# A change to a kernel

A Trainium2 kernel in Tile for eight cores. Each change is traced through the code before it is run; then its result is given, and at the end why.

## The inputs

From the reference program:

~~~python
kernel_name = 'mk_seq_preln_d1_jaxref_r8_eccf03'
~~~

The reference program's inputs, by name, type and shape, before any split over the cores:

~~~text
L0_attn_hidden_states: bfloat16 [1, 1024, 512]
L0_attn_qkv_w: bfloat16 [12288, 512]
L0_attn_out_w: bfloat16 [512, 4096]
L0_attn_gate_w: bfloat16 [4096, 512]
L0_attn_norm_w: bfloat16 [4096]
L0_ffn_W_gate: bfloat16 [512, 8]
L0_ffn_b_gate: bfloat16 [8]
L0_ffn_W_e: bfloat16 [8, 512, 512]
L0_ffn_b_e: bfloat16 [8, 512]
~~~

## The kernel

This version passes the check below.

~~~python
import numpy as np
import ml_dtypes
from concourse import mybir
import concourse.bass as bass
F32 = mybir.dt.float32
BF16 = mybir.dt.bfloat16
F16 = mybir.dt.float16
ACT = mybir.ActivationFunctionType
OP = mybir.AluOpType
ENG = mybir.EngineType
GROUPS = [list(range(8))]
AX = ("core_a", "core_b", "hbm")
H = 4
C = 128
NCH = 8
EPS = 1e-5
PF = 528
def input_shard_spec():
    return {
        "L0_attn_qkv_w": (AX, None),
        "L0_attn_out_w": (None, AX),
        "L0_attn_gate_w": (AX, None),
        "L0_attn_norm_w": (AX,),
    }
def _tables():
    heads = 32
    base = 1.0 / 2.0 ** (8.0 / heads)
    factor = 1.0 - 1 / (32 - 1 + 1e-05) + 1e-05
    slope = (base ** (np.arange(heads) + 1.0)) * factor
    i = np.arange(C)
    diff = i[None, :] - i[:, None]
    mask = np.where(diff[None] >= 0, np.exp(-slope[:, None, None] * np.maximum(diff, 0)[None]), 0.0)
    kdec = np.exp(-slope[:, None] * (C - 1 - i)[None])
    qdec = np.exp(-slope[:, None] * (i + 1)[None])
    bd = np.exp(-slope * C)
    tab = np.zeros((8, 128, H * C + 8), np.float32)
    qd = np.zeros((8, 128, H * C), np.float32)
    for r in range(8):
        hs = slice(r * H, r * H + H)
        tab[r, :, : H * C] = mask[hs].transpose(1, 0, 2).reshape(128, H * C)
        tab[r, :, H * C : H * C + H] = kdec[hs].T
        tab[r, :, H * C + H :] = bd[hs][None]
        qd[r] = qdec[hs].reshape(1, H * C)
    p = np.arange(128)
    selr = np.zeros((128, 2, 2, 16), np.float32)
    for c in range(2):
        selr[:, c, c, :] = p[:, None] % 16 == np.arange(16)[None]
    selr = selr.reshape(128, 2, 32)
    same = (p[:, None] % 32 == np.arange(32)[None]).astype(np.float32)
    cb = np.concatenate(
        [np.eye(128, dtype=np.float32), selr.reshape(128, 64), np.tile(selr, (1, 1, 4)).reshape(128, 256), same], 1)
    avg = 0.25 * (p[:, None] % 32 == p[None] % 32)
    m8 = 0.5 * (np.arange(8)[None] % 4 == (p // 32)[:, None])
    cf = np.concatenate([avg, m8, -avg], 1).astype(np.float32)
    return tab, qd.astype(ml_dtypes.bfloat16), cb.astype(ml_dtypes.bfloat16), cf
def kernel(tc, ins, outs):
    nc = tc.nc
    x = ins["L0_attn_hidden_states"]
    qkv_w, out_w = ins["L0_attn_qkv_w"], ins["L0_attn_out_w"]
    gate_w, norm_w = ins["L0_attn_gate_w"], ins["L0_attn_norm_w"]
    w_gate, b_gate = ins["L0_ffn_W_gate"], ins["L0_ffn_b_gate"]
    w_e, b_e = ins["L0_ffn_W_e"], ins["L0_ffn_b_e"]
    out = outs[0]
    tab_np, qd_np, cb_np, cf_np = _tables()
    tab_d = nc.inline_tensor(tab_np, name="dectab")
    qd_d = nc.inline_tensor(qd_np, name="qdectab")
    cb_d = nc.inline_tensor(cb_np, name="cbtab")
    cf_d = nc.inline_tensor(cf_np, name="cftab")
    with (
        tc.sbuf_pool(name="const", bufs=1) as cp,
        tc.sbuf_pool(name="work", bufs=2) as wp,
        tc.psum_pool(name="pp", bufs=2) as pp,
        tc.psum_pool(name="pa", bufs=1) as pa,
    ):
        cb = cp.tile([128, 480], BF16, name="cb")
        ident = cb[:, 0:128]
        selr = cb[:, 128:192].rearrange("p (c m) -> p c m", c=2)
        selr4 = cb[:, 192:448].rearrange("p (c m) -> p c m", c=2)
        same = cb[:, 448:480]
        cf = cp.tile([128, 264], F32, name="cf")
        avg, m8, navg = cf[:, 0:128], cf[:, 128:136], cf[:, 136:264]
        id16 = cp.tile([128, 128], F16, name="id16")
        xr = x[0].rearrange("(q c p) d -> q p c d", p=128, c=2)
        xt = [cp.tile([128, 2, 512], BF16, name=f"xt{q}") for q in range(4)]
        wn = [cp.tile([128, H, 512], BF16, name=f"wn{t}") for t in range(4)]
        own = cp.tile([128, 4, 512], BF16, name="own")
        qkv_r = qkv_w[:, :].rearrange("(h t d) k -> t d h k", t=3, d=128)
        nc.scalar.dma_start(out=cb[:, 0:128], in_=cb_d[:, 0:128])
        nc.sync.dma_start(out=xt[0][:, 0, :], in_=xr[0][:, 0, :])
        nc.sync.dma_start(out=wn[1][:, 0:2, :], in_=qkv_r[1][:, 0:2, :])
        nc.sync.dma_start(out=wn[1][:, 2:4, :], in_=qkv_r[1][:, 2:4, :])
        nc.scalar.dma_start(out=xt[0][:, 1, :], in_=xr[0][:, 1, :])
        nc.sync.dma_start(out=wn[0][:, 0:2, :], in_=qkv_r[0][:, 0:2, :])
        nc.sync.dma_start(out=wn[0][:, 2:4, :], in_=qkv_r[0][:, 2:4, :])
        nc.sync.dma_start(out=wn[2][:], in_=qkv_r[2])
        nc.sync.dma_start(out=wn[3][:], in_=gate_w[:, :].rearrange("(h d) k -> d h k", d=128))
        nc.sync.dma_start(out=xt[1][:], in_=xr[1])
        pid = nc.sync.partition_id()
        tab = cp.tile([128, H * C + 8], F32, name="tab")
        nc.sync.dma_start(out=tab[:], in_=tab_d[bass.ds(pid, 1), :, :].rearrange("r p f -> (r p) f"))
        nw = cp.tile([128, H], BF16, name="nw")
        with nc.allow_non_contiguous_dma(reason="512 norm weights"):
            nc.sync.dma_start(out=nw[:], in_=norm_w[:].rearrange("(h d) -> d h", d=128))
        nc.sync.dma_start(out=own[:], in_=out_w[:, :].rearrange("(b n) e -> n b e", n=128))
        qdt = cp.tile([128, H * C], BF16, name="qdt")
        nc.sync.dma_start(out=qdt[:], in_=qd_d[bass.ds(pid, 1), :, :].rearrange("r p f -> (r p) f"))
        for q in (2, 3):
            nc.sync.dma_start(out=xt[q][:], in_=xr[q])
        nc.sync.dma_start(out=cf[:], in_=cf_d[:, :])
        nc.sync.dma_start(out=cb[:, 128:480], in_=cb_d[:, 128:480])
        wg = cp.tile([128, 4, 8], BF16, name="wg")
        with nc.allow_non_contiguous_dma(reason="router weights"):
            nc.sync.dma_start(out=wg[:], in_=w_gate[:, :].rearrange("(k p) e -> p k e", p=128))
        bg = cp.tile([1, 8], BF16, name="bg")
        nc.sync.dma_start(out=bg[:], in_=b_gate[:].rearrange("(o e) -> o e", o=1))
        be = cp.tile([1, 8 * 512], BF16, name="be")
        nc.sync.dma_start(out=be[:], in_=b_e[:, :].rearrange("(o e) h -> o (e h)", o=1))
        xown = cp.tile([128, 4, 128], BF16, name="xown")
        xo = x[0].rearrange("(q c s t) (j f) -> s c j t q f", q=4, c=2, s=8, t=16, j=4)
        for j in range(4):
            for c in range(2):
                nc.sync.dma_start(
                    out=xown[j * 32 + c * 16 : j * 32 + c * 16 + 16, :, :],
                    in_=xo[bass.ds(pid, 1), c, j, :, :, :].rearrange("s t q f -> (s t) q f"),
                )
        we = []
        for e in range(8):
            t = cp.tile([128, 4, 512], BF16, name=f"we{e}")
            nc.sync.dma_start(out=t[:], in_=w_e[e].rearrange("(k p) h -> p k h", p=128))
            we.append(t)
        ones = cp.tile([128, 512], BF16, name="ones")
        nc.vector.memset(ones[:], 1.0)
        mhalf = cp.tile([128, 1], F32, name="mhalf")
        nc.vector.memset(mhalf[:], -0.5)
        eps2 = cp.tile([128, 2], F32, name="eps2")
        nc.vector.memset(eps2[:, 0:1], 0.0)
        nc.vector.memset(eps2[:, 1:2], EPS)
        nc.vector.tensor_copy(id16[:], ident)
        warm = cp.tile([128, 8], F32, name="warm")
        nc.scalar.activation(warm[:], ones[:, 0:8], ACT.Silu)
        wT = [cp.tile([128, 4, 512], BF16, name=f"wT{t}") for t in range(4)]
        owT = cp.tile([128, H, 512], F16, name="owT")
        xnT = [cp.tile([128, 4, 256], F16, name=f"xnT{q}") for q in range(4)]
        qT, kT, gt, vv = {}, {}, {}, {}
        part = [cp.tile([128, 2, PF], BF16, name=f"part{q}") for q in range(4)]
        recv = [cp.tile([128, 2, PF], BF16, name=f"recv{q}") for q in range(4)]
        gath = [cp.tile([32, 8, 512], BF16, name=f"gath{q}") for q in range(4)]
        for q in range(4):
            nc.gpsimd.memset(part[q][:, :, 512:PF], 0.0)
        nws = cp.tile([128, H], F32, name="nws")
        flip = [0]
        def evac(dst, src):
            flip[0] ^= 1
            if flip[0]:
                nc.vector.tensor_copy(dst, src)
            else:
                nc.scalar.copy(dst, src)
        def pow_rsqrt(dst):
            nc.gpsimd.tensor_tensor(dst, dst, mhalf[:], OP.pow)
        lnt = {}
        def keep_warm(n):
            ps = pa.tile([128, 512], F32, name="po")
            for _ in range(n):
                nc.tensor.matmul(ps[:], lhsT=ones[:, 0:128], rhs=ones[:], start=True, stop=True)
        def ln_a(q, c):
            st = wp.tile([128, 6], F32, name="st")
            mv = wp.tile([128, 2], F32, name=f"mv{c}")
            rs = wp.tile([128, 1], F32, name=f"rs{c}")
            nc.vector.bn_stats(st[:], xt[q][:, c, :])
            nc.vector.bn_aggr(mv[:], st[:])
            nc.vector.tensor_scalar(rs[:], mv[:, 1:2], EPS, None, OP.add)
            pow_rsqrt(rs[:])
            lnt[q, c] = mv, rs
        def ln_b(q, c):
            mv, rs = lnt[q, c]
            xn = wp.tile([128, 512], F16, name=f"xn{c}")
            nc.vector.tensor_scalar(xn[:], xt[q][:, c, :], mv[:, 0:1], rs[:], OP.subtract, OP.mult)
            lnt[q, c] = xn
        def tr_x(q, c, pool=pp, tag="proj"):
            ps = pool.tile([128, 4, 128], F16, name=tag)
            for k in range(4):
                nc.tensor.transpose(ps[:, k, :], lnt[q, c][:, k * 128 : (k + 1) * 128], id16[:])
            nc.vector.tensor_copy(xnT[q][:, :, c * 128 : (c + 1) * 128], ps[:])
        def tr_w(t, i, pool, tag, eng):
            ps = pool.tile([128, 4, 256], BF16, name=tag)
            for h in range(2):
                for k in range(4):
                    nc.tensor.transpose(
                        ps[:, k, h * 128 : (h + 1) * 128],
                        wn[t][:, 2 * i + h, k * 128 : (k + 1) * 128], ident)
            dst = wT[t][:, :, i * 256 : (i + 1) * 256]
            if eng:
                nc.scalar.copy(dst, ps[:])
            else:
                nc.vector.tensor_copy(dst, ps[:])
        def tr_o(h0):
            ps = pp.tile([128, 2, 512], BF16, name="proj")
            for h in range(2):
                for b in range(4):
                    nc.tensor.transpose(
                        ps[:, h, b * 128 : (b + 1) * 128],
                        own[:, b, (h0 + h) * 128 : (h0 + h + 1) * 128], ident)
            for h in range(2):
                nc.vector.tensor_scalar(owT[:, h0 + h, :], ps[:, h, :], nws[:, h0 + h : h0 + h + 1], None, OP.mult)
        def proj_t(q, t, i):
            ps = pp.tile([128, 2, 256], F32, name="proj")
            for h in range(2):
                for k in range(4):
                    nc.tensor.matmul(
                        ps[:, h, :], lhsT=wT[t][:, k, (2 * i + h) * 128 : (2 * i + h + 1) * 128],
                        rhs=xnT[q][:, k, :], start=(k == 0), stop=(k == 3))
            if t == 3:
                if i == 0:
                    gt[q] = wp.tile([128, H, 256], F32, name="gt")
                nc.scalar.activation(gt[q][:, 2 * i : 2 * i + 2, :], ps[:], ACT.Tanh, scale=0.5)
            else:
                d = (qT, kT)[t]
                if i == 0:
                    d[q] = wp.tile([128, H, 256], BF16, name=f"qk{t}")
                nc.scalar.activation(d[q][:, 2 * i : 2 * i + 2, :], ps[:], ACT.Silu)
        def proj_v(q, c):
            ps = pp.tile([128, 512], F32, name="proj")
            for k in range(4):
                nc.tensor.matmul(ps[:], lhsT=xnT[q][:, k, c * 128 : (c + 1) * 128],
                                 rhs=wT[2][:, k, :], start=(k == 0), stop=(k == 3))
            vv[q, c] = wp.tile([128, 512], BF16, name=f"vv{c}")
            nc.scalar.activation(vv[q, c][:], ps[:], ACT.Silu)
        kvs = {}
        T = {}
        mask = tab[:, 0 : H * C]
        def s1(c):
            q, o = c // 2, (c % 2) * 128
            sc = pa.tile([128, H, 128], F32, name="sc")
            for h in range(H):
                nc.tensor.matmul(sc[:, h, :], lhsT=kT[q][:, h, o : o + 128], rhs=qT[q][:, h, o : o + 128],
                                 start=True, stop=True)
            scT = wp.tile([128, H, 128], BF16, name="scT")
            nc.vector.tensor_tensor(scT[:].rearrange("p h i -> p (h i)"), sc[:].rearrange("p h i -> p (h i)"), mask, OP.mult)
            T["sc", c] = scT
            if c > 0:
                qd = wp.tile([128, H, 128], BF16, name="qd")
                nc.gpsimd.tensor_tensor(qd[:], qT[q][:, :, o : o + 128], qdt[:].rearrange("p (h i) -> p h i", h=H), OP.mult)
                T["qd", c] = qd
            if c < NCH - 1:
                kt = pa.tile([128, H, 128], BF16, name="kt")
                for h in range(H):
                    nc.tensor.transpose(kt[:, h, :], kT[q][:, h, o : o + 128], ident)
                kd = wp.tile([128, H, 128], BF16, name="kd")
                for h in range(H):
                    nc.scalar.mul(kd[:, h, :], kt[:, h, :], tab[:, H * C + h : H * C + h + 1])
                T["kd", c] = kd
        def s2(c):
            if c == NCH - 1:
                return
            v, kd = vv[c // 2, c % 2], T["kd", c]
            pk = pa.tile([128, H, 128], F32, name="pk")
            for h in range(H):
                nc.tensor.matmul(pk[:, h, :], lhsT=kd[:, h, :], rhs=v[:, h * 128 : (h + 1) * 128], start=True, stop=True)
            new = wp.tile([128, H, 128], BF16, name="kv", bufs=3)
            if c == 0:
                nc.vector.tensor_copy(new[:], pk[:])
            else:
                nc.vector.tensor_tensor(new[:], pk[:], T["od", c][:], OP.add)
            kvs[c + 1] = new
            if c + 1 < NCH - 1:
                od = wp.tile([128, H, 128], F32, name="od")
                nc.gpsimd.tensor_tensor(
                    od[:], new[:], tab[:, H * C + H : H * C + 2 * H].unsqueeze(2).to_broadcast([128, H, 128]), OP.mult)
                T["od", c + 1] = od
        def s3(c):
            q, o = c // 2, (c % 2) * 128
            v, scT, old = vv[q, c % 2], T["sc", c], kvs.get(c)
            at = pa.tile([128, H, 128], F32, name="at")
            for h in range(H):
                nc.tensor.matmul(at[:, h, :], lhsT=v[:, h * 128 : (h + 1) * 128], rhs=scT[:, h, :],
                                 start=True, stop=(old is None))
                if old is not None:
                    nc.tensor.matmul(at[:, h, :], lhsT=old[:, h, :], rhs=T["qd", c][:, h, :], start=False, stop=True)
            sq = wp.tile([128, H, 128], BF16, name="sq")
            nc.scalar.activation(sq[:], at[:], ACT.Square)
            g = wp.tile([128, H, 128], BF16, name="g")
            nc.vector.scalar_tensor_tensor(g[:], gt[q][:, :, o : o + 128], 1.0, at[:], OP.add, OP.mult)
            T["g", c], T["sq", c] = g, sq
        def s4(c):
            q = c // 2
            g, sq = T["g", c], T["sq", c]
            po = pa.tile([128, 512], F32, name="po")
            for h in range(H):
                nc.tensor.matmul(po[:], lhsT=g[:, h, :], rhs=owT[:, h, :], start=(h == 0), stop=(h == H - 1))
            ss = pa.tile([128, 1], F32, name="sm")
            for h in range(H):
                nc.tensor.matmul(ss[:], lhsT=sq[:, h, :], rhs=ones[:, 0:1], start=(h == 0), stop=(h == H - 1))
            p = part[q]
            nc.scalar.copy(p[:, c % 2, 0:512], po[:])
            nc.vector.tensor_copy(p[:, c % 2, 512:513], ss[:])
            nc.vector.tensor_tensor(p[:, c % 2, 513:514], ss[:], p[:, c % 2, 512:513], OP.subtract)
        def send(q):
            inc = cc.remote_dma_broadcast_einops(
                recv[q][:], part[q][:], remote_sem=cc.sems[q], rearrange="R (S t) c f -> S (R t) c f",
                sizes={"t": 16})
            cc.wait_inc(cc.sems[q], inc, acquire=[recv[q][:]])
        def m1a(q):
            r = recv[q]
            m1p = pa.tile([128, 132], F32, name="sm")
            o2, s2p = m1p[:, 0:128], m1p[:, 128:129]
            for c in range(2):
                for i in range(2):
                    nc.tensor.matmul(s2p, lhsT=selr4[:, c, :], rhs=r[:, c, 512 + i : 513 + i],
                                     start=(c + i == 0), stop=(c + i == 2))
            for c in range(2):
                for j in range(4):
                    nc.tensor.matmul(o2[32 * j : 32 * j + 32, :], lhsT=selr[:, c, :], rhs=r[:, c, j * 128 : (j + 1) * 128],
                                     start=(c == 0), stop=(c == 1), tile_position=(0, 32 * j))
            sv = wp.tile([128, 1], F32, name="sv")
            nc.vector.tensor_scalar(sv[:], s2p, 4096.0 * EPS, None, OP.add)
            pow_rsqrt(sv[:])
            T["o2", q], T["sv", q] = o2, sv
        def m1b(q):
            y = wp.tile([128, 128], F32, name="y")
            nc.vector.scalar_tensor_tensor(y[:], T["o2", q], T["sv", q][:], xown[:, q, :], OP.mult, OP.add)
            st = wp.tile([128, 6], F32, name="st2")
            nc.vector.bn_stats(st[:], y[:])
            mq = wp.tile([128, 2], F32, name="mq")
            nc.vector.bn_aggr(mq[:], st[:])
            nc.vector.scalar_tensor_tensor(mq[:, 1:2], mq[:, 0:1], mq[:, 0:1], mq[:, 1:2], OP.mult, OP.add)
            T["y", q], T["mq", q] = y, mq
        def m2a(q):
            mp = pa.tile([128, 4], F32, name="sm")
            nc.tensor.matmul(mp[:, 0:2], lhsT=avg, rhs=T["mq", q][:], start=True, stop=True)
            nc.tensor.matmul(mp[:, 2:3], lhsT=navg, rhs=T["mq", q][:, 0:1], start=True, stop=True)
            ms = wp.tile([128, 2], F32, name="ms")
            nc.vector.tensor_tensor(ms[:], mp[:, 0:2], eps2[:], OP.add)
            vr = wp.tile([128, 1], F32, name="vr")
            nc.vector.scalar_tensor_tensor(vr[:], mp[:, 2:3], ms[:, 0:1], ms[:, 1:2], OP.mult, OP.add)
            pow_rsqrt(vr[:])
            T["ms", q], T["vr", q] = ms, vr
        def m2b(q):
            yn = wp.tile([128, 128], F16, name="yn")
            nc.vector.tensor_scalar(yn[:], T["y", q][:], T["ms", q][:, 0:1], T["vr", q][:], OP.subtract, OP.mult)
            T["yn", q] = yn
        def m3(q):
            pt = pa.tile([128, 128], F16, name="kt")
            nc.tensor.transpose(pt[:], T["yn", q][:], id16[:])
            ynT = wp.tile([128, 4, 32], F16, name="ynT")
            nc.vector.tensor_copy(ynT[:].rearrange("p j t -> p (j t)"), pt[:])
            T["ynT", q] = ynT
        def m4z(q, g):
            z = pp.tile([128, 512], F32, name="proj")
            for i in range(4):
                e = 4 * g + i
                nc.tensor.matmul(z[32 * i : 32 * i + 32, :], lhsT=ones[0:1, 0:32], rhs=be[:, e * 512 : (e + 1) * 512],
                                 start=True, stop=False, tile_position=(0, 32 * i))
            T["z", q, g] = z
        def m4(q, g):
            ynT, z = T["ynT", q], T["z", q, g]
            for k in range(4):
                for i in range(4):
                    nc.tensor.matmul(z[32 * i : 32 * i + 32, :], lhsT=ynT[:, k, :], rhs=we[4 * g + i][:, k, :],
                                     start=False, stop=(k == 3), tile_position=(0, 32 * i))
            r = wp.tile([128, 512], BF16, name=f"r{g}")
            nc.scalar.activation(r[:], z[:], ACT.Relu)
            T["r", q, g] = r
        def m5(q):
            lg = pa.tile([128, 8], F32, name="sm")
            ynT = T["ynT", q]
            for i in range(4):
                nc.tensor.matmul(lg[32 * i : 32 * i + 32, :], lhsT=ones[0:1, 0:32], rhs=bg[:], start=True, stop=False,
                                 tile_position=(0, 32 * i))
            for k in range(4):
                for i in range(4):
                    nc.tensor.matmul(lg[32 * i : 32 * i + 32, :], lhsT=ynT[:, k, :], rhs=wg[:, k, :],
                                     start=False, stop=(k == 3), tile_position=(0, 32 * i))
            top = wp.tile([128, 8], F32, name="top")
            nc.vector.max(top[:], lg[:])
            ew = wp.tile([128, 8], F32, name="ew")
            nc.vector.scalar_tensor_tensor(ew[:], lg[:], top[:, 1:2], m8, OP.is_ge, OP.mult)
            w2 = wp.tile([128, 2], F32, name="w2")
            nc.vector.reduce_sum(w2[:], ew[:].rearrange("p (g e) -> p g e", g=2), axis=mybir.AxisListType.X)
            selw = wp.tile([128, 2, 32], BF16, name="selw")
            for g in range(2):
                nc.vector.tensor_scalar(selw[:, g, :], same, w2[:, g : g + 1], None, OP.mult)
            T["selw", q] = selw
        def m6(q):
            selw = T["selw", q]
            mo = pa.tile([128, 128], F32, name="po")
            for g in range(2):
                for j in range(4):
                    nc.tensor.matmul(mo[32 * j : 32 * j + 32, :], lhsT=selw[:, g, :], rhs=T["r", q, g][:, j * 128 : (j + 1) * 128],
                                     start=(g == 0), stop=(g == 1), tile_position=(0, 32 * j))
            yo = wp.tile([128, 128], BF16, name="yo")
            nc.vector.tensor_tensor(yo[:], mo[:], T["y", q][:], OP.add)
            inc = cc.remote_dma_broadcast_einops(
                gath[q][:], yo[:], remote_sem=cc.sems[4 + q], repeat="R (j p) f -> S p R (j f)", sizes={"p": 32})
            cc.wait_inc(cc.sems[4 + q], inc, acquire=[gath[q][:]])
            o_r = out[0].rearrange("(q c r t) d -> q c t r d", q=4, c=2, r=8)
            for c in range(2):
                (nc.sync, nc.scalar)[c].dma_start(out=o_r[q, c], in_=gath[q][c * 16 : (c + 1) * 16, :, :])
        def m4f(q):
            m4z(q, 0)
            m4(q, 0)
            m4z(q, 1)
            m4(q, 1)
        with (
            tc.collective(replica_groups=GROUPS, shared_outs=[t[:] for t in recv + gath], sems=8) as cc,
            tc.manual_schedule(engines={ENG.PE, ENG.Activation, ENG.DVE}),
        ):
            keep_warm(6)
            ln_a(0, 0)
            ln_a(0, 1)
            tr_w(1, 0, pp, "proj", 1)
            ln_b(0, 0)
            tr_w(1, 1, pp, "proj", 1)
            tr_x(0, 0, pa, "kt")
            ln_b(0, 1)
            tr_w(0, 0, pa, "sc", 1)
            tr_x(0, 1, pa, "at")
            proj_t(0, 1, 0)
            tr_w(0, 1, pa, "pk", 0)
            proj_t(0, 1, 1)
            tr_w(2, 0, pa, "sc", 0)
            proj_t(0, 0, 0)
            tr_w(2, 1, pa, "pk", 0)
            proj_t(0, 0, 1)
            nc.vector.tensor_scalar(nws[:], nw[:], 0.5 * 64.0, None, OP.mult)
            tr_w(3, 0, pa, "at", 0)
            proj_v(0, 0)
            tr_w(3, 1, pa, "po", 0)
            ln_a(1, 0)
            ln_a(1, 1)
            for q in range(4):
                a, b, n, p = 2 * q, 2 * q + 1, q + 1, q - 1
                s1(a)
                if q == 0:
                    tr_o(0)
                if q < 3:
                    proj_v(q, 1)
                s2(a)
                s1(b)
                if q == 2:
                    m6(0)
                if q < 3:
                    ln_b(n, 0)
                    ln_b(n, 1)
                if q > 0:
                    m1a(p)
                proj_t(q, 3, 0)
                if q == 0:
                    tr_o(2)
                proj_t(q, 3, 1)
                if q < 3:
                    tr_x(n, 0)
                    tr_x(n, 1)
                s2(b)
                if q > 0:
                    m1b(p)
                s3(a)
                if q < 3:
                    proj_t(n, 1, 0)
                else:
                    proj_v(q, 1)
                if q > 0:
                    m2a(p)
                s3(b)
                s4(a)
                if q > 0:
                    m2b(p)
                if q < 3:
                    proj_t(n, 1, 1)
                s4(b)
                send(q)
                if q > 0:
                    m3(p)
                if q < 2:
                    ln_a(q + 2, 0)
                    ln_a(q + 2, 1)
                if q < 3:
                    proj_t(n, 0, 0)
                    proj_t(n, 0, 1)
                    proj_v(n, 0)
                if q == 1:
                    m4f(0)
                    m5(0)
            m4f(1)
            m5(1)
            m1a(3)
            m4z(2, 0)
            m4(2, 0)
            m6(1)
            m1b(3)
            m4z(2, 1)
            m4(2, 1)
            m2a(3)
            m5(2)
            m4z(3, 0)
            m4z(3, 1)
            m2b(3)
            m6(2)
            m3(3)
            m4(3, 0)
            m5(3)
            m4(3, 1)
            m6(3)
~~~

## The check

Each version is built for the chip and then run in the instruction-level simulator with its race detector on. The run must end, and the outputs must be finite and agree with the reference within bounds. A version can fail by a data race, a semaphore race, a deadlock, NaN or inf, wrong values, a read of memory that it has not written, or a refusal by the build. The simulator fills memory that was never written with NaN and refuses most reads of bytes that still belong to an earlier tile. Tile gives a tile its slot at its first write; tiles of one tag take their slots in the order in which the code first writes them, while other ready work may be reordered; a deadlock over slots is found when the kernel is built.

## Change 1, to the kernel above

~~~diff
--- before.py
+++ after.py
@@ -51,7 +51,7 @@
         [np.eye(128, dtype=np.float32), selr.reshape(128, 64), np.tile(selr, (1, 1, 4)).reshape(128, 256), same], 1)
     avg = 0.25 * (p[:, None] % 32 == p[None] % 32)
     m8 = 0.5 * (np.arange(8)[None] % 4 == (p // 32)[:, None])
-    cf = np.concatenate([avg, m8, -avg], 1).astype(np.float32)
+    cf = np.concatenate([avg, m8], 1).astype(np.float32)
     return tab, qd.astype(ml_dtypes.bfloat16), cb.astype(ml_dtypes.bfloat16), cf
 def kernel(tc, ins, outs):
     nc = tc.nc
@@ -77,8 +77,8 @@
         selr = cb[:, 128:192].rearrange("p (c m) -> p c m", c=2)
         selr4 = cb[:, 192:448].rearrange("p (c m) -> p c m", c=2)
         same = cb[:, 448:480]
-        cf = cp.tile([128, 264], F32, name="cf")
-        avg, m8, navg = cf[:, 0:128], cf[:, 128:136], cf[:, 136:264]
+        cf = cp.tile([128, 136], F32, name="cf")
+        avg, m8 = cf[:, 0:128], cf[:, 128:136]
         id16 = cp.tile([128, 128], F16, name="id16")
         xr = x[0].rearrange("(q c p) d -> q p c d", p=128, c=2)
         xt = [cp.tile([128, 2, 512], BF16, name=f"xt{q}") for q in range(4)]
@@ -201,7 +201,7 @@
                         ps[:, h, b * 128 : (b + 1) * 128],
                         own[:, b, (h0 + h) * 128 : (h0 + h + 1) * 128], ident)
             for h in range(2):
-                nc.vector.tensor_scalar(owT[:, h0 + h, :], ps[:, h, :], nws[:, h0 + h : h0 + h + 1], None, OP.mult)
+                nc.scalar.mul(owT[:, h0 + h, :], ps[:, h, :], nws[:, h0 + h : h0 + h + 1])
         def proj_t(q, t, i):
             ps = pp.tile([128, 2, 256], F32, name="proj")
             for h in range(2):
@@ -276,15 +276,15 @@
                                  start=True, stop=(old is None))
                 if old is not None:
                     nc.tensor.matmul(at[:, h, :], lhsT=old[:, h, :], rhs=T["qd", c][:, h, :], start=False, stop=True)
+            g = wp.tile([128, H, 128], BF16, name="g")
+            nc.vector.scalar_tensor_tensor(g[:], gt[q][:, :, o : o + 128], 1.0, at[:], OP.add, OP.mult)
             sq = wp.tile([128, H, 128], BF16, name="sq")
             nc.scalar.activation(sq[:], at[:], ACT.Square)
-            g = wp.tile([128, H, 128], BF16, name="g")
-            nc.vector.scalar_tensor_tensor(g[:], gt[q][:, :, o : o + 128], 1.0, at[:], OP.add, OP.mult)
             T["g", c], T["sq", c] = g, sq
-        def s4(c):
+        def s4(c, tag="po"):
             q = c // 2
             g, sq = T["g", c], T["sq", c]
-            po = pa.tile([128, 512], F32, name="po")
+            po = pa.tile([128, 512], F32, name=tag)
             for h in range(H):
                 nc.tensor.matmul(po[:], lhsT=g[:, h, :], rhs=owT[:, h, :], start=(h == 0), stop=(h == H - 1))
             ss = pa.tile([128, 1], F32, name="sm")
@@ -327,11 +327,10 @@
         def m2a(q):
             mp = pa.tile([128, 4], F32, name="sm")
             nc.tensor.matmul(mp[:, 0:2], lhsT=avg, rhs=T["mq", q][:], start=True, stop=True)
-            nc.tensor.matmul(mp[:, 2:3], lhsT=navg, rhs=T["mq", q][:, 0:1], start=True, stop=True)
             ms = wp.tile([128, 2], F32, name="ms")
             nc.vector.tensor_tensor(ms[:], mp[:, 0:2], eps2[:], OP.add)
             vr = wp.tile([128, 1], F32, name="vr")
-            nc.vector.scalar_tensor_tensor(vr[:], mp[:, 2:3], ms[:, 0:1], ms[:, 1:2], OP.mult, OP.add)
+            nc.vector.scalar_tensor_tensor(vr[:], ms[:, 0:1], ms[:, 0:1], ms[:, 1:2], OP.mult, OP.subtract, reverse1=True)
             pow_rsqrt(vr[:])
             T["ms", q], T["vr", q] = ms, vr
         def m2b(q):
@@ -351,12 +350,14 @@
                 nc.tensor.matmul(z[32 * i : 32 * i + 32, :], lhsT=ones[0:1, 0:32], rhs=be[:, e * 512 : (e + 1) * 512],
                                  start=True, stop=False, tile_position=(0, 32 * i))
             T["z", q, g] = z
-        def m4(q, g):
+        def m4(q, g, ks=(0, 1, 2, 3)):
             ynT, z = T["ynT", q], T["z", q, g]
-            for k in range(4):
+            for k in ks:
                 for i in range(4):
                     nc.tensor.matmul(z[32 * i : 32 * i + 32, :], lhsT=ynT[:, k, :], rhs=we[4 * g + i][:, k, :],
                                      start=False, stop=(k == 3), tile_position=(0, 32 * i))
+            if 3 not in ks:
+                return
             r = wp.tile([128, 512], BF16, name=f"r{g}")
             nc.scalar.activation(r[:], z[:], ACT.Relu)
             T["r", q, g] = r
@@ -409,13 +410,13 @@
             ln_a(0, 1)
             tr_w(1, 0, pp, "proj", 1)
             ln_b(0, 0)
+            ln_b(0, 1)
+            tr_x(0, 0, pa, "kt")
             tr_w(1, 1, pp, "proj", 1)
-            tr_x(0, 0, pa, "kt")
-            ln_b(0, 1)
-            tr_w(0, 0, pa, "sc", 1)
             tr_x(0, 1, pa, "at")
+            tr_w(0, 0, pa, "sc", 0)
             proj_t(0, 1, 0)
-            tr_w(0, 1, pa, "pk", 0)
+            tr_w(0, 1, pa, "pk", 1)
             proj_t(0, 1, 1)
             tr_w(2, 0, pa, "sc", 0)
             proj_t(0, 0, 0)
@@ -425,15 +426,17 @@
             tr_w(3, 0, pa, "at", 0)
             proj_v(0, 0)
             tr_w(3, 1, pa, "po", 0)
-            ln_a(1, 0)
-            ln_a(1, 1)
             for q in range(4):
                 a, b, n, p = 2 * q, 2 * q + 1, q + 1, q - 1
                 s1(a)
                 if q == 0:
                     tr_o(0)
+                    ln_a(1, 0)
+                    ln_a(1, 1)
                 if q < 3:
                     proj_v(q, 1)
+                else:
+                    proj_t(q, 3, 0)
                 s2(a)
                 s1(b)
                 if q == 2:
@@ -441,32 +444,35 @@
                 if q < 3:
                     ln_b(n, 0)
                     ln_b(n, 1)
+                    proj_t(q, 3, 0)
                 if q > 0:
                     m1a(p)
-                proj_t(q, 3, 0)
                 if q == 0:
                     tr_o(2)
                 proj_t(q, 3, 1)
                 if q < 3:
-                    tr_x(n, 0)
-                    tr_x(n, 1)
+                    tr_x(n, 0, pa, "kt")
+                    tr_x(n, 1, pa, "po")
                 s2(b)
+                s3(a)
                 if q > 0:
                     m1b(p)
-                s3(a)
                 if q < 3:
                     proj_t(n, 1, 0)
                 else:
                     proj_v(q, 1)
+                s4(a)
+                s3(b)
                 if q > 0:
                     m2a(p)
-                s3(b)
-                s4(a)
+                if q < 3:
+                    proj_t(n, 1, 1)
+                else:
+                    m4z(1, 0)
+                    m4(1, 0)
                 if q > 0:
                     m2b(p)
-                if q < 3:
-                    proj_t(n, 1, 1)
-                s4(b)
+                s4(b, "po" if q < 3 else "pk")
                 send(q)
                 if q > 0:
                     m3(p)
@@ -479,22 +485,25 @@
                     proj_v(n, 0)
                 if q == 1:
                     m4f(0)
-                    m5(0)
-            m4f(1)
-            m5(1)
+                if q in (1, 2):
+                    m5(p)
+            m4z(1, 1)
+            m4(1, 1)
+            m4z(2, 0)
+            m4(2, 0, (0, 1))
             m1a(3)
-            m4z(2, 0)
-            m4(2, 0)
-            m6(1)
+            m4(2, 0, (2, 3))
             m1b(3)
             m4z(2, 1)
             m4(2, 1)
+            m6(1)
             m2a(3)
             m5(2)
+            m2b(3)
             m4z(3, 0)
             m4z(3, 1)
-            m2b(3)
             m6(2)
+            keep_warm(1)
             m3(3)
             m4(3, 0)
             m5(3)
~~~

### Trace

1. The hunks, in order.
 - `cf` loses `-avg`: table and tile go from 264 to 136 columns, and `navg` is gone.
 - `tr_o`: the scaled evacuation of `ps` into `owT` moves from DVE to ACT, with `nws` as scale.
 - `s3`: `g` (DVE) is now written before `sq` (ACT); both read PSUM tag `at`.
 - `s4` gets a tag argument, `po` or `pk`.
 - `m2a`: the `navg` matmul goes, and `vr` is computed from `ms` with `reverse1=True`.
 - `m4` takes `ks` and may return before the Relu.
 - Prologue: `ln_b(0, 1)`, `tr_x`, `tr_w(1,1)` and `tr_w(0,0)` are reordered, and two evacuation engines swap.
 - Loop: `ln_a(1, *)`, `proj_t(q,3,0)`, `tr_x` (tags `kt`, `po`), `s3`, `m1b`, `s4(a)`, `m2a`, `proj_t(n,1,1)`, `s4(b)` are reordered. `m4z(1,0)`/`m4(1,0)` enter trip 3, and `m5(p)` runs in trips 1 and 2.
 - Tail: `m4(2,0)` is split around `m1a(3)`, `m6(1)` moves behind `m4(2,1)`, `m2b(3)` moves up, and `keep_warm(1)` is added.

2. `cf`. `cf_d[:, :]` is 128 + 8 = 136 columns and the tile is `[128, 136]`, so the DMA shapes agree. `navg` had one reader, the deleted matmul. Nothing else names it.

3. `tr_o`. Does ACT see `nws` before it is written? `nc.vector.tensor_scalar(nws[:], nw[:], 0.5 * 64.0, ...)` stands before the loop, and `tr_o(0)` is in trip 0. Tile orders the read across engines. ACT reads bf16 PSUM and writes F16 SBUF, and the Trainium skill lets ScalarE read PSUM at any dtype. The scale is a `[128,1]` F32 column, the same form as `tab` in `s1`. This closes.

4. `m2a` values. `ms` is [mean + 0, E + EPS], where E is the averaged `mq[:, 1:2]`. The instruction forms mean·mean, then subtracts with operands reversed, if the flag means what its name says: (E + EPS) − mean². The old form was (−mean)·mean + E + EPS, which is equal. All operands are SBUF F32. The printed lines do not define `reverse1`, so its acceptance is not shown, but the algebra fits it exactly.

5. Prologue. `tr_x(0,0,pa,"kt")` needs `lnt[0,0]` from `ln_b(0,0)`, and `tr_x(0,1,pa,"at")` needs `ln_b(0,1)`; both precede. `proj_t(0,1,0)` reads `wT[1]` columns 0–255 and `xnT[0]`, all written above it. The next user of `sc`, `tr_w(2,0)`, follows the evacuation of `tr_w(0,0)`. `pk` is likewise written by `tr_w(0,1)` and evacuated before `tr_w(2,1)`. No circular wait arises here.

6. PSUM tags in the loop. The pools give `proj` 2 slots, and `po`, `sc`, `at`, `kt`, `pk`, `sm` one each.
 - Trip 0: `kt` is written in `s1(1)`, read by ACT muls in the same call, then reused by `tr_x(1,0)`. `po` goes from `tr_w(3,1)` to `tr_x(1,1)` to `s4(0)` to `s4(1)`, each evacuated inside its own call.
 - Trip 2: `m6(0)` uses `po` and reads it before `tr_x(3,1)`. `sm` runs `m1a(1)`, read last by `m1b(1)`, then `s4(4)`, `m2a(1)`, `s4(5)`, `m5(1)`. `m1b` stands before `s4(a)`, so `sm` is free in time.
 - Trip 3: `s4(7,"pk")` follows `s2(6)`, whose readers of `pk` are finished in program order. `m4z(1,0)` takes a `proj` slot and `m4(1,0)` empties it.

 All close. In `s3`, both `at` readers precede the next `at` write, whichever comes first.

7. `m4(1,0)` in trip 3 reads `T["ynT", 1]`, set by `m3(1)` in trip 2. `ynT` has 2 slots: `m3(2)` in trip 3 takes the slot of `ynT(0)`, last read in trip 1 by `m4f(0)` and `m5(0)`. `ynT(3)` needs `ynT(1)` finished, and `m4(1,1)` and `m5(1)` are both before `m3(3)`. This closes.

8. Split `m4(2,0)`. First call: k = 0, 1, no stop, return. Second: k = 2, 3, stop, Relu. Between them `m1a(3)` writes only `sm`, a different PSUM tile, so its start flags do not clear z's bits: the Trainium skill's PSUM page confines the clear to the bank × quadrants written. z keeps its `proj` slot meanwhile and `m1a` takes none. Fine.

9. SBUF tags around the moved `m6(1)`. Tail order after the change:
 `m4z(1,1)`, `m4(1,1)`, `m4z(2,0)`, `m4(2,0,(0,1))`, `m1a(3)`, `m4(2,0,(2,3))`, `m1b(3)`, `m4z(2,1)`, `m4(2,1)`, `m6(1)`, `m2a(3)`, `m5(2)`, `m2b(3)`, …, `m6(2)`.
 - `r0`, `r1` (2 slots each): r(2) takes the slots of r(0), read by `m6(0)` in trip 2. r(3) needs r(1), read by `m6(1)` before `m4(3,0)`. Closes.
 - `selw`: `m5(2)` takes the slot of selw(0), and `m5(3)` that of selw(1). Both were read earlier. Closes.
 - `y`: is a slot free at `m1b(3)`? `y = wp.tile([128, 128], F32, name="y")` has no `bufs` of its own, and `wp` has `bufs=2`. The reader to watch is in `m6`: `nc.vector.tensor_tensor(yo[:], mo[:], T["y", q][:], OP.add)`.

10. The `y` slots counted by hand.
 - Trip 1: `m1b(0)` writes y(0), slot 0.
 - Trip 2: `m6(0)` comes after `s1(b)` and reads y(0) for the last time; slot 0 becomes free. Then `m1b(1)` writes y(1), slot 1.
 - Trip 3: `m1b(2)` writes y(2), slot 0.
 - Tail, at `m1b(3)`: y(1) still waits for `m6(1)`, and y(2) still waits for `m6(2)`. Both slots are held and y(3) is the third live tile.

 In the code before the change, `m6(1)` stood directly before `m1b(3)`, so slot 1 was released there.

11. Can the schedule get round this? The first write of y(3) is `nc.vector.scalar_tensor_tensor(y[:], T["o2", q], ...)` on DVE. The last read of y(1) is the DVE add in `m6(1)`, and that of y(2) the DVE add in `m6(2)`. The block is under `tc.manual_schedule(engines={ENG.PE, ENG.Activation, ENG.DVE})`, so DVE keeps the written order. `m1b(3)` waits for a slot that only a later instruction of the same queue can free. The reads are direct operands, with no copy of y made earlier. The cycle is closed within one engine and does not depend on timing.

12. Remaining places. `keep_warm(1)` takes `po` after `m6(2)` has read its `mo`, and `m6(3)` takes it afterwards. `m4z(3,0)` and `m4z(3,1)` hold both `proj` slots, with `proj` next used by nobody before `m4(3,*)`. `sm` between `m1a(3)` and `m1b(3)` has no other user. `m2b(3)` needs only `vr` from `m2a(3)`. These close.

13. Weighing. The only open point met earlier is whether `reverse1` is accepted, and nothing printed speaks against it. The `y` cycle is certain on every schedule: three live tiles on two slots, with the release behind the waiter on DVE. A slot deadlock is found while the kernel is built, so no wrong value or race can come first. The forecast is a deadlock over the `y` slots at `m1b(3)`.

Verdict before the run: it deadlocks (chance of passing: 3 in 100).

### Result

The version deadlocked.

~~~text
concourse.bass_interp.DeadlockException: Deadlock detected!
Tile y_1478 (needed by I-1479, InstTensorScalarPtr from kernel.py::320) is waiting for a slot of tag 'y' (without tag= or offset=, a tile's tag is its name) of pool 'work' (bufs=2); all of that tag's slots are held by y_1100, y_1325.
If the tiles on a line above must be live at the same time, raise bufs= for their tag or give some of them another tag.
Core 0, ins I-1481, InstBNStats from kernel.py::322 deadlocked waiting for instruction I-1479, InstTensorScalarPtr from kernel.py::320 to complete in instruction I-1481
Core 0, ins I-1483, InstBNStatsAggregate from kernel.py::324 deadlocked waiting for instruction I-1481, InstBNStats from kernel.py::322 to complete in instruction I-1483
Core 0, ins I-1484, InstTensorScalarPtr from kernel.py::325 deadlocked waiting for instruction I-1483, InstBNStatsAggregate from kernel.py::324 to complete in instruction I-1484
Core 0, ins I-1518, InstTensorTensor from kernel.py::392 deadlocked waiting for instruction I-1484, InstTensorScalarPtr from kernel.py::325 to start in instruction I-1518
Core 0, ins I-1519, InstRemoteDMABroadcastHostgenTriggerAnt from kernel.py::393 deadlocked waiting for instruction I-1518, InstTensorTensor from kernel.py::392 to complete in instruction I-1519
Core 0, ins I-1520, InstRemoteWaitInc from kernel.py::395 deadlocked waiting for instruction I-1519, InstRemoteDMABroadcastHostgenTriggerAnt from kernel.py::393 to complete in instruction I-1520
Core 0, ins I-1521, InstDMACopy from kernel.py::398 deadlocked waiting for instruction I-1520, InstRemoteWaitInc from kernel.py::395 to complete in instruction I-1521
Core 0, ins I-1522, InstDMACopy from kernel.py::398 deadlocked waiting for instruction I-1520, InstRemoteWaitInc from kernel.py::395 to complete in instruction I-1522
Core 0, ins I-1524, InstMatmult from kernel.py::329 deadlocked waiting for instruction I-1483, InstBNStatsAggregate from kernel.py::324 to complete in instruction I-1524
[cut]
~~~

## Trying a fix

Steps 10 and 11 found this. y_1478 is y(3), first written at I-1479 in `m1b(3)`; holders y_1100 and y_1325 are y(1) and y(2), awaiting `m6(1)` and `m6(2)`. The later `m6(1)` is intended, so tag `y` needs a third slot. The message is cut.

~~~diff
--- before.py
+++ after.py
@@ -317,5 +317,5 @@
             T["o2", q], T["sv", q] = o2, sv
         def m1b(q):
-            y = wp.tile([128, 128], F32, name="y")
+            y = wp.tile([128, 128], F32, name="y", bufs=3)
             nc.vector.scalar_tensor_tensor(y[:], T["o2", q], T["sv", q][:], xown[:, q, :], OP.mult, OP.add)
             st = wp.tile([128, 6], F32, name="st2")
~~~

With three slots y(3) takes the one of y(0), last read by `m6(0)` in trip 2, so `m1b(3)` waits for nothing behind it on DVE. The cost is 512 bytes per partition; the printed tiles come to about 205 KB against roughly 213 KB usable. The other tags, recounted over the moved calls, close. What remains is whether `reverse1=True` is accepted with the expected operand order, a modest risk. Chance of passing: 90 in 100.

The patched version passed the check.

The run confirms that a third `y` slot ends the deadlock and that the build accepts `reverse1=True`. It was a simulator run and not one on a chip. The patch cures the fault for the check and adds no order: all of the change stays, `m6(1)` behind `m1b(3)` included. It gives up 512 bytes per partition. The forecast's space total was estimated, and the run shows only that the tiles fit.

## Why change 1 failed

The deciding rule comes from the message and the code: a first write waits for a free slot of its tag, and here that release lies later in the same fixed order, since `tc.manual_schedule` lists `ENG.DVE`. Before the change `m6(1)` stood directly before `m1b(3)` and freed the slot.

On a chip. The build stops while the instructions are being ordered, so no program exists and nothing reaches a chip.

The trace in hindsight. Steps 10 and 11 decided it, and they hold.

Step 12 is false in "`m2b(3)` needs only `vr` from `m2a(3)`": `m2b` reads three tiles, `T["y", q]`, `T["ms", q]` and `T["vr", q]`, so it needs `ms` from `m2a(3)` too, and y(3) from `m1b(3)`. The finding does not rest on it.

Step 4 left open whether `reverse1`, which no printed line defines, is accepted. The patched version keeps that call and meets the reference bounds, which settles the doubt for the check. The trace named no second fault, and the run showed none.

To carry over. When a change moves a tile's last reader past a later first write of the same tag in a manually ordered schedule, count the live tiles at that write against `bufs`, and check whether the instruction that frees a slot is ordered behind the one that waits for it.
